# Two-layer token network with attention, expert mixture and routed feed-forward

A Trainium2 kernel in raw Bass, and a series of changes to it. Each change is traced through the code, then its result is given.

The kernel runs five stages one after another over 64 pairs of batch items, and keeps the hidden state of all pairs in `h_all` in SBUF. Each stage takes its own buffers from an `ExitStack` and runs one program for each engine it uses; the programs load its constants by DMA, do any one-time setup and loop over the pairs. All stages share one PSUM tensor. `each_pair` peels the first trips, runs the middle ones in `Fori` two at a time and drains the last, while `live(d)` opens the steps that work on pair t - d. Hand-overs between engines go through named semaphores, most of which count pairs in the loops, waited for with `after` or `wait_ge`. `end_stage` clears the semaphores and places a barrier over all engines before the next stage, and the last stage stores the result to `out`.

## The inputs

The reference program's inputs, by name, type and shape:

~~~text
x: float32 [128, 128, 64, 3]
L0_tok_ln0_g: float32 [192]
L0_tok_ln0_b: float32 [192]
L0_tok_ln1_g: float32 [128]
L0_tok_ln1_b: float32 [128]
L0_tok_conv1_w: float32 [128, 128, 5, 3]
L0_tok_conv1_b: float32 [128]
L0_tok_conv2_w: float32 [128, 128, 5, 2]
L0_tok_conv2_b: float32 [128]
L0_tok_conv3_w: float32 [256, 128, 5, 2]
L0_tok_conv3_b: float32 [256]
L0_tok_out_w: float32 [128, 64]
L0_tok_out_b: float32 [64]
L0_attn_conv_w: float32 [64, 64, 5]
L0_attn_conv_b: float32 [64]
L0_attn_sqrt_beta: float32 [1, 1, 64]
L0_attn_ln_w: float32 [64]
L0_attn_ln_b: float32 [64]
L0_attn_q_w: float32 [64, 64]
L0_attn_q_b: float32 [64]
L0_attn_k_w: float32 [64, 64]
L0_attn_k_b: float32 [64]
L0_attn_v_w: float32 [64, 64]
L0_attn_v_b: float32 [64]
L0_attn_out_w: float32 [64, 64]
L0_attn_out_b: float32 [64]
L0_attn_gammas: float32 [8, 1, 1]
L0_ffn_router_w: float32 [8, 64]
L0_ffn_w1: float32 [8, 64, 64]
L0_ffn_b1: float32 [8, 64]
L0_ffn_w2: float32 [8, 64, 64]
L0_ffn_b2: float32 [8, 64]
L1_attn_W_Q: float32 [256, 64]
L1_attn_W_K: float32 [64, 64]
L1_attn_W_V: float32 [64, 64]
L1_attn_wq: float32 [4, 64]
L1_attn_wk: float32 [64]
L1_attn_wv: float32 [64]
L1_attn_Wg0: float32 [64, 128]
L1_attn_bg0: float32 [64]
L1_attn_Wg1: float32 [64, 128]
L1_attn_bg1: float32 [64]
L1_attn_Wout: float32 [64, 128]
L1_attn_bout: float32 [64]
L1_ffn_route_id: int32 [64]
L1_ffn_Wi: float32 [128, 64]
L1_ffn_bi: float32 [128]
L1_ffn_Wr: float32 [2, 16, 128, 128]
L1_ffn_br: float32 [2, 16, 128]
L1_ffn_Ws: float32 [2, 1, 128, 128]
L1_ffn_bs: float32 [2, 1, 128]
L1_ffn_Wo: float32 [64, 128]
L1_ffn_bo: float32 [64]
~~~

## The kernel

This version passes the check below. Parts that the changes do not touch are left out, as marked.

~~~python
from contextlib import ExitStack
import concourse.bass as bass
import numpy as np
from concourse import mybir
F32 = mybir.dt.float32
BF16 = mybir.dt.bfloat16
I32 = mybir.dt.int32
ALU = mybir.AluOpType
ACT = mybir.ActivationFunctionType
AX_X = mybir.AxisListType.X
B, T, J, D = 128, 128, 64, 64
PAIRS = B // 2
HALF = T // 2
H0, DK = 8, 8
SL, SH = H0 * HALF, H0 * T
SA = SL + SH
NEXP = 8
NH1, C1, WIN, ROT = 4, 64, 16, 16
QB = 32
NBLK = 2 * T // QB
KW = QB + WIN
HID, NRT = 128, 16
EPS = 1e-5
def after(eng, sem, count):
    if isinstance(count, int) and count <= 0:
        return
    eng.wait_ge(sem, count)
# ... lines 28 to 32 left out
def each_pair(eng, depth, body):
    peel = max(2, depth + depth % 2)
    for t in range(peel):
        body(t, t % 2, lambda d, t=t: 0 <= t - d)
    with eng.Fori(peel, PAIRS - 1, 2) as i:
        body(i, 0, lambda d: True)
        body(i + 1, 1, lambda d: True)
    for t in range(PAIRS, PAIRS + depth):
        body(t, t % 2, lambda d, t=t: t - d < PAIRS)
def tower(nc, a, out):
    ctx = ExitStack()
    with ctx:
        def sb(name, shape, dt=F32, c=ctx):
            return c.enter_context(nc.sbuf_tensor(name, shape, dt))
        stage_sems = []
        def sem(name):
            stage_sems.append(nc.alloc_semaphore(name))
            return stage_sems[-1]
        def end_stage():
            nc.clear_and_free_semaphores(list(stage_sems))
            stage_sems.clear()
            nc.all_engine_barrier()
        psum = ctx.enter_context(nc.psum_tensor("psum", [128, 8, 512], F32))
        h_all = sb("h_all", [128, PAIRS, 2, D])
        ident = sb("ident", [128, 128])
        setup = sem("setup")
        st = Stage(nc, a, out, sb, sem, psum, h_all, ident)
        with nc.Block() as block:
            @block.sync
            def _(sp):
                sp.dma_start(ident[:], a["c_ident"]).then_inc(setup, 16)
                sp.wait_ge(setup, 16)
        with ExitStack() as c:
            token_stage(st, c)
        end_stage()
        with ExitStack() as c:
            distance_attention_stage(st, c)
        end_stage()
        with ExitStack() as c:
            mixture_stage(st, c)
        end_stage()
        with ExitStack() as c:
            window_attention_stage(st, c)
        end_stage()
        with ExitStack() as c:
            routed_stage(st, c)
class Stage:
    def __init__(self, nc, a, out, sb, sem, psum, h_all, ident):
        self.nc, self.a, self.out, self.sb, self.sem = nc, a, out, sb, sem
        self.psum, self.h_all, self.ident = psum, h_all, ident
def token_stage(st, c):
    nc, a, psum, h_all, ident = st.nc, st.a, st.psum, st.h_all, st.ident
    def sb(n, s, dt=F32):
        return st.sb(n, s, dt, c)
    def sem(n):
        return st.sem(n)
    w1 = sb("w1", [128, 15, 128])
    w2 = sb("w2", [128, 10, 128])
# ... lines 91 to 133 left out
    with nc.Block() as block:
        @block.sync
        def _(sp):
            for dst, src in consts:
                sp.dma_start(dst, src).then_inc(loaded, 16)
            def body(t, par, live):
                if live(0) and not (isinstance(t, int) and t >= PAIRS):
                    after(sp, scaled, t - 1)
                    sp.dma_start(xin[:, par], a["x"][bass.ds(2 * t, 2)].rearrange("g t k -> t g k")).then_inc(x_loaded[par], 16)
            each_pair(sp, 0, body)
        @block.gpsimd
        def _(pool):
            for buf in (cin1, cin2, cin3):
                pool.memset(buf[:], 0.0).then_inc(zeroed, 1)
            pool.memset(mv[:], 1.0).then_inc(zeroed, 1)
            pool.memset(ones[:], 1.0).then_inc(zeroed, 1)
# ... lines 150 to 223 left out
        def _(act):
            act.preload_act_table_set("natural_log_exp_and_others")
            act.wait_ge(loaded, 16 * len(consts))
            def body(t, par, live):
                q = 1 - par
                if live(6) if isinstance(t, int) and t >= PAIRS else True:
                    act.wait_ge(var_ready, t + 1)
                    act.activation(lnv[:], mv[:, :, 1], ACT.Ln, bias=EPS).then_inc(ln_done, 1)
                    act.wait_ge(ln_done, t + 1)
                    act.activation(rstd[:], lnv[:], ACT.Exp, scale=-0.5).then_inc(rstd_ready, 1)
                if live(1):
                    after(act, conv1_done, t)
                    after(act, normed, t - 0)
                    act.activation(y1[:, q], c1, ACT.Relu, bias=bias[:, 0:1]).then_inc(act1, 1)
                if live(3):
                    after(act, conv2_done, t - 2)
                    act.activation(y2[:, q], c2, ACT.Relu, bias=bias[:, 1:2]).then_inc(act2, 1)
                if live(7):
                    after(act, res_turned, t - 6)
                    after(act, projected, t - 8)
                    act.activation(resT[:, q].rearrange("p (s g t) -> p g s t", s=2, g=2),
                                   pT[:, 0:256].rearrange("p (g s t) -> p g s t", g=2, s=2), ACT.Copy).then_inc(resT_ready, 1)
                if live(5):
                    after(act, conv3_done, t - 4)
                    act.activation(y3[:, q, :, 0], c3[:, 0], ACT.Relu, bias=bias[:, 2:3])
                    act.activation(y3[:, q, :, 1], c3[:, 1], ACT.Relu, bias=bias[:, 3:4]).then_inc(act3, 1)
# ... lines 250 to 295 left out
def distance_attention_stage(st, c):
# ... lines 297 to 299 left out
    def sem(n):
        return st.sem("at_" + n)
# ... lines 302 to 318 left out
    QT = sb("QT", [128, 2, 2 * T])
    KT = sb("KT", [128, 2, 4, 2 * T])
    V9 = sb("V9", [128, 2, 2, H0, DK + 1])
    E = sb("E", [128, 2, SA])
    R = sb("R", [128, SA + 1])
    mx = sb("mx", [128, 2, 16])
    rT = sb("rT", [128, 16])
    PTL, PTH = sb("PTL", [64, H0, 128]), sb("PTH", [128, H0, 128])
# ... lines 327 to 331 left out
    S = psum[:, 0:3].rearrange("p b n -> p (b n)")
    X, Y = psum[:, 3], psum[:, 4]
    O = X[:, 0:288].rearrange("p (n g e) -> p n g e", g=2, e=DK + 1)
    loaded, zeroed, g_step, fold, fold_mm = (sem(n) for n in ("loaded", "zeroed", "g_step", "fold", "fold_mm"))
    names = """h_copied stats1 var1 ln1 rstd1 x_ready x_turned xT_ready conv_done stats2 var2 ln2 rstd2 hid_ready
               hid_turned hT_ready q_done q_ready k_done k_ready v_done v_ready s_done max1 x1_ready e1_ready
               scan_done recip1 dist1 d_ready ln_d exp_d eff_ready s2_done max2 x2_ready p_ready pt_turned pt_ready pv_done
               recip2 rs_ready att_ready a_turned aT_ready out_done h_written""".split()
    s = {n: sem(n) for n in names}
    consts = [(convw[:], a["a_conv"]), (beta[:], a["a_beta"].partition_broadcast(65)), (wraw[:], a["a_w"]), (lnw[:], a["a_lnw"]),
              (lnb_sel[:], a["a_lnb"]), (wo[:], a["a_wo"]), (gam[:], a["a_gam"].partition_broadcast(128)), (posg[:], a["c_pos"]),
              (cont[:], a["c_cont"].partition_broadcast(128)), (maskl[:], a["c_maskl"]), (maskh[:], a["c_maskh"]),
              (identb[:], a["c_identb"]), (rowm[:], a["c_rowm"])]
    def parts(ap):
        return (ap[:, 0:SL].rearrange("p (h k) -> p h k", h=H0), ap[:, SL:SA].rearrange("p (h k) -> p h k", h=H0))
    def spread(col, k):
        return col.unsqueeze(2).to_broadcast([128, H0, k])
    with nc.Block() as block:
        @block.sync
        def _(sp):
            for dst, src in consts:
                sp.dma_start(dst, src).then_inc(loaded, 16)
        @block.gpsimd
        def _(pool):
# ... lines 356 to 362 left out
        def _(dve):
            def carry():
                dve.tensor_copy(scrap[:], ident[:, 0:1])
            dve.wait_ge(loaded, 16 * len(consts))
            dve.wait_ge(zeroed, 8)
            n = [0]
            def link(ins):
                n[0] += 1
                ins.then_inc(fold, 1)
                dve.wait_ge(fold, n[0])
            link(dve.tensor_tensor(bsq[:], beta[:], beta[:], ALU.mult))
            link(dve.tensor_scalar(omb[:], bsq[:], -1.0, 1.0, ALU.mult, ALU.add))
            link(dve.tensor_scalar(opb[:], bsq[:], 1.0, None, ALU.add))
            link(dve.tensor_tensor(convw[:], convw[:], omb[:].unsqueeze(1).to_broadcast([65, 5, D]), ALU.mult))
            link(dve.tensor_tensor(diag[:], ident[0:64, 0:64], opb[0:64], ALU.mult))
            link(dve.tensor_tensor(convw[0:64, 4], convw[0:64, 4], diag[:], ALU.add))
            dve.wait_ge(fold_mm, 1)
            link(dve.scalar_tensor_tensor(out=waug[:, 0:512], in0=wraw[:, 0:512], scalar=lnw[:, 0:1], in1=X[0:65, 0:512],
                                          op0=ALU.mult, op1=ALU.add))
            link(dve.scalar_tensor_tensor(out=waug[:, 512:576], in0=wraw[:, 512:576], scalar=lnw[:, 0:1], in1=Y[0:65, 0:64],
                                          op0=ALU.mult, op1=ALU.add))
            link(dve.tensor_scalar(waug[:, 0:256], waug[:, 0:256], float(DK) ** -0.5, None, ALU.mult))
            dve.wait_ge(g_step, 3)
            link(dve.scalar_tensor_tensor(out=gsq[:], in0=gam[:], scalar=0.0, in1=gtmp[:], op0=ALU.max, op1=ALU.add))
# ... lines 387 to 389 left out
            def body(t, par, live):
                q = 1 - par
                if live(2):
# ... lines 393 to 397 left out
                    after(dve, s["recip2"], t - 1)
                    dve.tensor_tensor(rs[:], rs[:], rowm[:], ALU.mult).then_inc(s["rs_ready"], 1)
                    after(dve, s["rs_ready"], t - 1)
                    for g in range(2):
# ... lines 402 to 415 left out
                if live(0):
                    dve.tensor_copy(hcur[:], h_all[:, bass.ds(t, 1)].rearrange("p u s d -> p (u s) d")).then_inc(s["h_copied"], 1)
                    after(dve, s["h_copied"], t + 1)
                    for k in range(2):
# ... lines 420 to 429 left out
                if live(1):
                    after(dve, s["e1_ready"], t)
                    dve.tensor_tensor_scan(R[:, 0:SA][:, ::-1], cont[:, ::-1], E[:, q, ::-1], 0.0, ALU.mult, ALU.add).then_inc(s["scan_done"], 1)
                    after(dve, s["scan_done"], t)
                    for k, ap in enumerate(parts(R)):
# ... lines 435 to 472 left out
        def _(act):
# ... lines 474 to 477 left out
            act.wait_ge(g_step, 1)
            act.activation(gtmp[:], gtmp[:], ACT.Exp, scale=-1.0).then_inc(g_step, 1)
            act.wait_ge(g_step, 2)
            act.activation(gtmp[:], gtmp[:], ACT.Ln, bias=1.0).then_inc(g_step, 1)
            def body(t, par, live):
                q = 1 - par
                if live(1):
                    after(act, s["x1_ready"], t)
                    act.activation(E[:, q], E[:, q], ACT.Exp).then_inc(s["e1_ready"], 1)
                if live(0):
                    after(act, s["var1"], t + 1)
                    act.activation(lnv[:, 0:2], mv[:, 0:2, 1], ACT.Ln, bias=EPS).then_inc(s["ln1"], 1)
                    after(act, s["ln1"], t + 1)
                    act.activation(rstd[:, 0:2], lnv[:, 0:2], ACT.Exp, scale=-0.5).then_inc(s["rstd1"], 1)
                    after(act, s["x_turned"], t + 1)
                    act.activation(xT[0:64, :, 4:4 + T].rearrange("p g (s t) -> p s g t", s=2),
# ... lines 494 to 500 left out
                if live(0):
                    after(act, s["var2"], t + 1)
                    act.activation(lnv[:, 2:4], mv[:, 2:4, 1], ACT.Ln, bias=1e-12).then_inc(s["ln2"], 1)
                    after(act, s["ln2"], t + 1)
                    act.activation(rstd[:, 2:4], lnv[:, 2:4], ACT.Exp, scale=-0.5).then_inc(s["rstd2"], 1)
                if live(1):
                    after(act, s["ln_d"], t)
                    act.activation(E[:, q], E[:, q], ACT.Exp, scale=0.5).then_inc(s["exp_d"], 1)
                    after(act, s["exp_d"], t)
                    act.activation(E[:, q], E[:, q], ACT.Exp, scale=-1.0).then_inc(s["eff_ready"], 1)
                if live(0):
                    after(act, s["hid_turned"], t + 1)
# ... lines 513 to 525 left out
                if live(1):
                    after(act, s["x2_ready"], t)
                    act.activation(E[:, q], E[:, q], ACT.Exp).then_inc(s["p_ready"], 1)
                    for r in range(4):
                        after(act, s["pt_turned"], (t - 1) * 4 + r + 1)
# ... lines 531 to 536 left out
            each_pair(act, 2, body)
        @block.tensor
        def _(pe):
            def carry(bank=X):
                pe.matmul(bank[:, 511:512], identb[:], identb[:, 0:1], start=True, stop=True)
            pe.wait_ge(loaded, 16 * len(consts))
            pe.wait_ge(zeroed, 8)
            pe.matmul(X[0:65, 0:512], lnb_sel[:], wraw[0:64, 0:512], start=True, stop=True)
            pe.matmul(Y[0:65, 0:64], lnb_sel[:], wraw[0:64, 512:576], start=True, stop=True).then_inc(fold_mm, 1)
            pe.wait_ge(fold, 13)
            def body(t, par, live):
                q = 1 - par
                if live(1):
                    after(pe, s["k_ready"], t)
                    after(pe, s["s2_done"], t - 1)
                    pe.matmul(S[:, 0:512], identb[:], maskl[:], start=True, stop=False, skip_group_check=True)
                    for b in (1, 2):
                        pe.matmul(S[:, 512 * b:512 * b + 512], identb[:], maskh[:], start=True, stop=False, skip_group_check=True)
                    for h in range(H0):
                        for k, base, w in ((0, HALF * h, HALF), (1, SL + T * h, T)):
# ... lines 557 to 624 left out
def mixture_stage(st, c):
# ... lines 626 to 628 left out
    def sem(n):
        return st.sem("moe_" + n)
    NP = NEXP // 2
# ... lines 632 to 640 left out
    G = sb("G", [128, NP, 2 * T])
# ... lines 642 to 649 left out
    with nc.Block() as block:
        @block.sync
        def _(sp):
            for dst, src in consts:
                sp.dma_start(dst, src).then_inc(loaded, 16)
        @block.vector
        def _(dve):
# ... lines 657 to 659 left out
            def body(t, par, live):
                q = 1 - par
                if live(0):
                    dve.tensor_copy(hcur[:], h_all[:, bass.ds(t, 1)].rearrange("p u s d -> p (u s) d")).then_inc(s["h_copied"], 1)
                    after(dve, s["h_copied"], t + 1)
                    for k in range(2):
# ... lines 666 to 722 left out
        def _(act):
            act.wait_ge(loaded, 16 * len(consts))
            def body(t, par, live):
                q = 1 - par
                if live(0):
                    act.preload_act_table_set("natural_log_exp_and_others")
                    after(act, s["var1"], t + 1)
                    act.activation(lnv[:], mv[:, :, 1], ACT.Ln, bias=EPS).then_inc(s["ln1"], 1)
                    after(act, s["ln1"], t + 1)
                    act.activation(rstd[:], lnv[:], ACT.Exp, scale=-0.5).then_inc(s["rstd1"], 1)
                    after(act, s["t_turned"], t + 1)
                    act.activation(xT[:], pX[:, 0:256], ACT.Copy).then_inc(s["xT_ready"], 1)
                    after(act, s["d_done"], t + 1)
                    act.activation(e12[:], d12[:], ACT.Exp).then_inc(s["e_done"], 1)
                    after(act, s["w_turned"], t + 1)
                    act.activation(tokT[:, par], pW[:, 0:256], ACT.Copy).then_inc(s["tokT_ready"], 1)
                    after(act, s["up_done"], t + 1)
                    after(act, s["down_done"], t)
                    for k in range(2):
                        i = act.activation(G[:, 2 * k:2 * k + 2].rearrange("p e n -> p (e n)"), pH[:, k], ACT.Gelu)
                    i.then_inc(s["gelu_done"], 1)
            each_pair(act, 1, body)
# ... lines 745 to 747 left out
            def body(t, par, live):
                q = 1 - par
                if live(0):
                    after(pe, s["t_ready"], t + 1)
                    after(pe, s["lg_ready"], t)
                    for k in range(2):
                        i = pe.transpose(pX[:, 128 * k:128 * k + 128], tok[:, k], ident[:])
                    i.then_inc(s["t_turned"], 1)
                if live(1):
                    after(pe, s["g_ready"], t)
                    after(pe, s["h_written"], t - 1)
                    for k in range(2):
                        n = slice(128 * k, 128 * k + 128)
                        pe.matmul(pY[:, 64 * k:64 * k + 64], tokT[:, q, n], b2[:], start=True, stop=False)
                        for e in range(NP):
                            i = pe.matmul(pY[:, 64 * k:64 * k + 64], G[:, e, n], w2[:, e], start=False, stop=e == NP - 1)
                    i.then_inc(s["down_done"], 1)
                if live(0):
                    after(pe, s["xT_ready"], t + 1)
                    for k in range(2):
                        i = pe.matmul(pX[:, 8 * k:8 * k + 8], xT[:, 128 * k:128 * k + 128], router[:], start=True, stop=True)
                    i.then_inc(s["logits"], 1)
                    after(pe, s["lg_ready2"], t + 1)
                    after(pe, s["tokT_ready"], t)
                    for k in range(2):
                        i = pe.transpose(pW[:, 128 * k:128 * k + 128], tok[:, k], ident[:])
                    i.then_inc(s["w_turned"], 1)
                    after(pe, s["tokT_ready"], t + 1)
                    after(pe, s["gelu_done"], t)
                    for e in range(NP):
                        i = pe.matmul(pH[:, e // 2, 256 * (e % 2):256 * (e % 2) + 256], w1[:, e], tokT[:, par], start=True, stop=True)
                    i.then_inc(s["up_done"], 1)
                    for e in range(NP):
                        i = pe.matmul(pC[:, e // 2, 256 * (e % 2):256 * (e % 2) + 256], sel[:, e], tokT[:, par], start=True, stop=True)
                    i.then_inc(s["cb_done"], 1)
            each_pair(pe, 1, body)
def window_attention_stage(st, c):
# ... lines 785 to 787 left out
    def sem(n):
        return st.sem("wa_" + n)
    NG = NH1 + 2
    W = NG * C1
    PIECES = [(0, 0, 16, 0, 32), (1, 0, 0, 16, 48), (2, 0, 0, 48, 16), (2, 1, 16, 0, 32), (3, 1, 0, 16, 48)]
# ... lines 793 to 803 left out
    QT, KT = sb("QT", [C1, NBLK, NH1, QB]), sb("KT", [C1, 2, WIN + T])
    mx, P0 = sb("mx", [128, NBLK]), sb("P0", [128, NBLK, KW])
    PZ, PT = sb("PZ", [128, len(PIECES), 2, 192]), sb("PT", [128, len(PIECES) * 2, 128])
    rs, os = sb("rs", [128, NBLK]), sb("os", [128, NBLK * C1 + 64])
    OT = sb("OT", [65, 2, NH1, 128])
    stats, mv, lnv, rstd = sb("stats", [128, 2, 6]), sb("mv", [128, 2, 2]), sb("lnv", [128, 2]), sb("rstd", [128, 2])
    scrap = sb("scrap", [128, 1])
    p0, pQ, p3, pP, pO = psum[:, 0], psum[:, 1:3], psum[:, 3], psum[:, 4:6], psum[:, 6:8]
    osb = os[:, 0:NBLK * C1].rearrange("p (n c) -> p n c", n=NBLK)
    names = """h_copied stats1 var1 ln1 rstd1 x_ready x_turned xT_ready qkv_done sq_done ms_done lnms_done rn_done n_done w_done
               r_done rope_ready q_turned k_turned q_ready k_ready s_done max_done p0_ready pz_ready p_turned p_ready pv_done
               rs_done os_done ro_done os_ready o_turned OT_ready out_done h_written""".split()
    s = {n: sem(n) for n in names}
    loaded, zeroed, fold, fold_mm = sem("loaded"), sem("zeroed"), sem("fold"), sem("fold_mm")
    consts = [(wqkv[:], a["w_qkv"]), (wn[:], a["w_norm"].partition_broadcast(128)), (cosq[:], a["c_cosq"]), (sinq[:], a["c_sinq"]),
              (coso[:], a["c_coso"]), (sino[:], a["c_sino"]), (mask[:], a["c_maskw"]), (identb[:], a["c_identb"]),
              (wg[:], a["w_g"]), (wo4[:], a["w_o"]), (mrow[:], a["w_bout"])]
    with nc.Block() as block:
        @block.sync
        def _(sp):
            for dst, src in consts:
                sp.dma_start(dst, src).then_inc(loaded, 16)
        @block.gpsimd
        def _(pool):
            for k, (buf, v) in enumerate(((x[:], 0.0), (qkv[:, :, :, W:W + 1], 1.0), (KT[:], 0.0), (PZ[:], 0.0), (os[:], 0.0), (OT[64:65], 1.0))):
                pool.memset(buf, v).then_inc(zeroed, 1)
                pool.wait_ge(zeroed, k + 1)
        @block.vector
        def _(dve):
            def carry():
                dve.tensor_copy(scrap[:], ident[:, 0:1])
            dve.wait_ge(loaded, 16 * len(consts))
            dve.wait_ge(zeroed, 6)
            dve.wait_ge(fold_mm, 1)
            dve.tensor_tensor(mw[:], p0[0:65, 0:256].rearrange("p (h d) -> p h d", h=NH1), mrow[:], ALU.add).then_inc(fold, 1)
            def rotate(v, cos, sin, tmp, sign, sem_mul, sem_out, n):
                x1, x2 = v[:, :, C1 - ROT:C1:2], v[:, :, C1 - ROT + 1:C1:2]
                for o, (u, w) in zip(tmp, ((x1, cos), (x2, sin), (x1, sin), (x2, cos))):
                    i = dve.tensor_tensor(o[:], u, w[:], ALU.mult)
                i.then_inc(sem_mul, 1)
                after(dve, sem_mul, n)
                dve.tensor_tensor(x1, tmp[0][:], tmp[1][:], ALU.subtract if sign > 0 else ALU.add)
                i = dve.tensor_tensor(x2, tmp[3][:], tmp[2][:], ALU.add if sign > 0 else ALU.subtract)
                i.then_inc(sem_out, 1)
            def body(t, par, live):
# ... lines 849 to 862 left out
                if live(0):
                    dve.tensor_copy(hcur[:], h_all[:, bass.ds(t, 1)].rearrange("p u s d -> p (u s) d")).then_inc(s["h_copied"], 1)
                    after(dve, s["h_copied"], t + 1)
                    for k in range(2):
# ... lines 867 to 872 left out
                if live(1):
# ... lines 874 to 877 left out
                    after(dve, s["pz_ready"], t - 1)
                    dve.tensor_tensor(P0[:], sc, mx[:].unsqueeze(2).to_broadcast([128, NBLK, KW]), ALU.subtract).then_inc(s["p0_ready"], 1)
                if live(0):
                    after(dve, s["rstd1"], t + 1)
# ... lines 882 to 885 left out
                    after(dve, s["sq_done"], t + 1)
                    dve.tensor_reduce(ms[:], sq[:].rearrange("p k (g c) -> p (k g) c", c=C1), AX_X, ALU.add).then_inc(s["ms_done"], 1)
                if live(2):
                    after(dve, s["out_done"], t - 1)
                    hv = h_all[:, bass.ds(t - 2, 1)].rearrange("p u s d -> p (u s) d")
                    dve.tensor_tensor(hv, p0[:, 0:128].rearrange("p (s d) -> p s d", s=2), hv, ALU.add).then_inc(s["h_written"], 1)
                if live(0):
# ... lines 893 to 912 left out
                    for k in range(2):
                        g = slice(NG * k, NG * k + NG)
                        vk = v[:, k, 0:W].rearrange("p (g c) -> p g c", g=NG)
                        dve.tensor_tensor(vk[:, :, C1 - ROT:C1:2], rt[0][:, g], rt[1][:, g], ALU.subtract)
                        i = dve.tensor_tensor(vk[:, :, C1 - ROT + 1:C1:2], rt[2][:, g], rt[3][:, g], ALU.add)
                    i.then_inc(s["rope_ready"], 1)
            each_pair(dve, 2, body)
        @block.scalar
        def _(act):
            act.preload_act_table_set("natural_log_exp_and_others")
            act.wait_ge(loaded, 16 * len(consts))
            act.wait_ge(zeroed, 6)
            def body(t, par, live):
                if live(0):
                    after(act, s["var1"], t + 1)
                    act.activation(lnv[:], mv[:, :, 1], ACT.Ln, bias=EPS).then_inc(s["ln1"], 1)
                    after(act, s["ln1"], t + 1)
                    act.activation(rstd[:], lnv[:], ACT.Exp, scale=-0.5).then_inc(s["rstd1"], 1)
                if live(1):
                    after(act, s["p0_ready"], t)
                    after(act, s["p_turned"], (t - 1) * 3)
                    for n, (kind, _, w0, k0, w) in enumerate(PIECES):
                        b = 4 * (kind // 2) + kind % 2
                        i = act.activation(PZ[:, n, :, k0:k0 + w], P0[:, b:b + 3:2, w0:w0 + w], ACT.Exp, scale=C1 ** -0.5)
                    i.then_inc(s["pz_ready"], 1)
                if live(0):
                    after(act, s["x_turned"], t + 1)
                    act.activation(xT[:], p0[0:64, 0:256], ACT.Copy).then_inc(s["xT_ready"], 1)
                if live(2):
                    after(act, s["o_turned"], t - 1)
                    for k in range(2):
                        i = act.activation(OT[0:64, k].rearrange("p h (n q) -> p n h q", n=4), pP[0:64, k].rearrange("p (n h q) -> p n h q", n=4, h=NH1), ACT.Copy)
                    i.then_inc(s["OT_ready"], 1)
                if live(0):
                    after(act, s["qkv_done"], t + 1)
                    for k in range(2):
                        i = act.activation(sq[:, k], pQ[:, k, 0:W], ACT.Square)
                    i.then_inc(s["sq_done"], 1)
                    after(act, s["ms_done"], t + 1)
                    act.activation(lnms[:], ms[:], ACT.Ln, bias=1e-8, scale=1.0 / C1).then_inc(s["lnms_done"], 1)
                    after(act, s["lnms_done"], t + 1)
                    act.activation(rn[:], lnms[:], ACT.Exp, scale=-0.5).then_inc(s["rn_done"], 1)
                    after(act, s["q_turned"], t + 1)
                    for k in range(2):
                        i = act.activation(QT[:, 4 * k:4 * k + 4].rearrange("p n h q -> p h n q"), pQ[0:64, k].rearrange("p (h n q) -> p h n q", h=NH1, n=4), ACT.Copy)
                    i.then_inc(s["q_ready"], 1)
                    after(act, s["k_turned"], t + 1)
                    act.activation(KT[:, :, WIN:].rearrange("p g (k t) -> p k g t", k=2), p3[0:64, 0:256].rearrange("p (k g t) -> p k g t", k=2, g=2), ACT.Copy)\
                       .then_inc(s["k_ready"], 1)
                if live(1):
                    for r in range(3):
                        after(act, s["p_turned"], (t - 1) * 3 + r + 1)
                        w = 4 if r < 2 else 2
                        act.activation(PT[:, 4 * r:4 * r + w].rearrange("p m n -> p (m n)"), pP[:, r % 2, 0:128 * w], ACT.Copy).then_inc(s["p_ready"], 1)
            each_pair(act, 2, body)
        @block.tensor
        def _(pe):
            pe.wait_ge(loaded, 16 * len(consts))
            pe.wait_ge(zeroed, 6)
            for h in range(NH1):
                i = pe.matmul(p0[0:65, 64 * h:64 * h + 64], wg[:, h], wo4[:, h // 2], start=True, stop=True)
            i.then_inc(fold_mm, 1)
            pe.wait_ge(fold, 1)
            def body(t, par, live):
                q = 1 - par
                if live(1):
                    after(pe, s["q_ready"], t)
                    after(pe, s["k_ready"], t)
                    pe.matmul(p3[:, 0:NBLK * KW], identb[:], mask[:], start=True, stop=False, skip_group_check=True)
                    for n in range(NBLK):
                        k, g, b = n // 4, n // 2 % 2, n % 2
                        i = pe.matmul(p3[:, KW * n:KW * n + KW], QT[:, n].rearrange("p h q -> p (h q)"), KT[:, g, 64 * k + 32 * b:64 * k + 32 * b + KW],
                                      start=False, stop=True, skip_group_check=True)
                    i.then_inc(s["s_done"], 1)
# ... lines 987 to 1038 left out
            each_pair(pe, 2, body)
def routed_stage(st, c):
    nc, a, psum, h_all, ident, out = st.nc, st.a, st.psum, st.h_all, st.ident, st.out
    def sb(n, s, dt=F32):
        return st.sb("rf_" + n, s, dt, c)
    def sem(n):
        return st.sem("rf_" + n)
# ... lines 1046 to 1064 left out
    with nc.Block() as block:
        @block.sync
        def _(sp):
            for dst, src in consts:
                sp.dma_start(dst, src).then_inc(loaded, 16)
            sp.wait_ge(fold, 6)
            def body(t, par, live):
                q = 1 - par
                if live(0):
                    after(sp, s["weff_ready"], t - 1)
                    n = sp.value_load(rx[0:1, bass.ds(t, 1)], min_val=0, max_val=NRT)
                    sp.dma_start(wsel[:, par].rearrange("p l n -> p (l n)"), a["r_wr"][bass.ds(n, 1)].rearrange("e p n -> (e p) n")).then_inc(w_loaded[par], 16)
            each_pair(sp, 0, body)
        @block.gpsimd
        def _(pool):
            for k, (buf, v) in enumerate(((x[:], 0.0), (ones[:], 1.0))):
                pool.memset(buf, v).then_inc(zeroed, 1)
                pool.wait_ge(zeroed, k + 1)
            pool.wait_ge(fold, 7)
            def body(t, par, live):
                after(pool, s["fin_ready"], t + 1)
                for g in range(2):
                    pool.dma_start(out[bass.ds(2 * t + g, 1)].rearrange("b (s t) d -> t (b s) d", s=2), fin[64 * g:64 * g + 64, par]).then_inc(stored[par], 16)
            each_pair(pool, 0, body)
            for k in range(2):
                pool.wait_ge(stored[k], 32 * PAIRS // 2)
        @block.vector
        def _(dve):
# ... lines 1093 to 1096 left out
            n = [0]
            def link(ins):
                n[0] += 1
                ins.then_inc(fold, 1)
                dve.wait_ge(fold, n[0])
            link(dve.tensor_copy(rf[:], ri[:]))
            link(dve.tensor_scalar(rv[:], rf[:], 0.0, None, ALU.is_ge))
# ... lines 1104 to 1108 left out
            def body(t, par, live):
                q = 1 - par
                if live(0):
                    after(dve, w_loaded[par], count16(t, par))
                    after(dve, s["H3_ready"], t - 1)
                    dve.tensor_tensor(weff[:, par], wsel[:, par], ws[:], ALU.add).then_inc(s["weff_ready"], 1)
                    after(dve, s["x_ready"], t)
                    dve.tensor_copy(hcur[:], h_all[:, bass.ds(t, 1)].rearrange("p u s d -> p (u s) d")).then_inc(s["h_copied"], 1)
                    after(dve, s["h_copied"], t + 1)
                    for k in range(2):
                        i = dve.bn_stats(stats[:, k], hcur[:, k])
                    i.then_inc(s["stats1"], 1)
                    after_all(dve, carry, (s["stats1"], t + 1))
                    for k in range(2):
                        i = dve.bn_aggr(mv[:, k], stats[:, k])
                    i.then_inc(s["var1"], 1)
                    after(dve, s["rstd1"], t + 1)
                    after(dve, s["x_turned"], t)
                    for k in range(2):
                        i = dve.tensor_scalar(x[:, k, 0:D], hcur[:, k], mv[:, k, 0:1], rstd[:, k:k + 1], ALU.subtract, ALU.mult)
                    i.then_inc(s["x_ready"], 1)
                if live(2):
                    after(dve, s["out_done"], t - 1)
                    if not isinstance(t, int) or t >= 4:
                        after(dve, stored[par], count16(t - 4, par) * 2)
                    dve.tensor_tensor(fin[:, par], pO[:, 0:128].rearrange("p (s d) -> p s d", s=2),
                                      h_all[:, bass.ds(t - 2, 1)].rearrange("p u s d -> p (u s) d"), ALU.add).then_inc(s["fin_ready"], 1)
            each_pair(dve, 2, body)
        @block.scalar
        def _(act):
            act.preload_act_table_set("natural_log_exp_and_others")
            act.wait_ge(loaded, 16 * len(consts))
            def body(t, par, live):
                q = 1 - par
                if live(0):
                    after(act, s["var1"], t + 1)
                    act.activation(lnv[:], mv[:, :, 1], ACT.Ln, bias=EPS).then_inc(s["ln1"], 1)
                    after(act, s["ln1"], t + 1)
                    act.activation(rstd[:], lnv[:], ACT.Exp, scale=-0.5).then_inc(s["rstd1"], 1)
                if live(1):
                    after(act, s["l1_done"], t)
                    act.activation(H2[:], pB[:, 0:256], ACT.Relu, bias=weff[:, q, 0, HID:HID + 1]).then_inc(s["H2_ready"], 1)
                if live(0):
                    after(act, s["x_turned"], t + 1)
                    act.activation(xT[:], pX[0:64, 0:256], ACT.Copy).then_inc(s["xT_ready"], 1)
                if live(1):
                    after(act, s["l2_done"], t)
                    after(act, s["out_done"], t - 1)
                    act.activation(H3[:], pC[:, 0:256], ACT.Relu, bias=weff[:, q, 1, HID:HID + 1]).then_inc(s["H3_ready"], 1)
                if live(0):
                    after(act, s["in_done"], t + 1)
                    act.activation(H1[:, par], pA[:, 0:256], ACT.Relu, bias=bi[:]).then_inc(s["H1_ready"], 1)
# ... lines 1161 to 1165 left out
            def body(t, par, live):
                q = 1 - par
                if live(1):
                    after(pe, s["H1_ready"], t)
                    after(pe, s["weff_ready"], t)
                    pe.matmul(pB[:, 0:256], weff[:, q, 0, 0:HID], H1[:, q], start=True, stop=True).then_inc(s["l1_done"], 1)
                if live(0):
                    after(pe, s["x_ready"], t + 1)
                    for k in range(2):
                        i = pe.transpose(pX[:, 128 * k:128 * k + 128], x[:, k], ident[:])
                    i.then_inc(s["x_turned"], 1)
                if live(1):
                    after(pe, s["H2_ready"], t)
                    pe.matmul(pC[:, 0:256], weff[:, q, 1, 0:HID], H2[:], start=True, stop=True).then_inc(s["l2_done"], 1)
                if live(0):
                    after(pe, s["xT_ready"], t + 1)
                    pe.matmul(pA[:, 0:256], wi[:], xT[:], start=True, stop=True).then_inc(s["in_done"], 1)
                if live(1):
                    after(pe, s["H3_ready"], t)
                    after(pe, s["fin_ready"], t - 1)
                    for k in range(2):
                        pe.matmul(pO[:, 64 * k:64 * k + 64], H3[:, 128 * k:128 * k + 128], wo[:], start=True, stop=False)
                        i = pe.matmul(pO[:, 64 * k:64 * k + 64], ones[:], bo[:], start=False, stop=True)
                    i.then_inc(s["out_done"], 1)
            each_pair(pe, 2, body)
def _host_constants(i):
    import ml_dtypes
    f = {k: np.asarray(v) for k, v in i.items()}
    r = {}
    r["x"] = np.ascontiguousarray(f["x"].reshape(B, T, J * 3))
    r["w1"] = np.ascontiguousarray(f["L0_tok_conv1_w"].transpose(1, 2, 3, 0).reshape(T, 15, T))
    r["w2"] = np.ascontiguousarray(f["L0_tok_conv2_w"].transpose(1, 2, 3, 0).reshape(T, 10, T))
    r["w3"] = np.ascontiguousarray(f["L0_tok_conv3_w"].transpose(1, 2, 3, 0).reshape(T, 10, 2 * T))
    r["conv_bias"] = np.stack([f["L0_tok_conv1_b"], f["L0_tok_conv2_b"], f["L0_tok_conv3_b"][:T], f["L0_tok_conv3_b"][T:]], axis=1)
    r["ln0"] = np.stack([f[k].reshape(J, 3).T for k in ("L0_tok_ln0_g", "L0_tok_ln0_b")])
    r["ln1"] = np.stack([f[k].reshape(J, 2).T for k in ("L0_tok_ln1_g", "L0_tok_ln1_b")])
    r["ln1c"] = np.stack([f["L0_tok_ln1_g"], f["L0_tok_ln1_b"]], axis=1)
    r["out_w"], r["out_b"] = f["L0_tok_out_w"], f["L0_tok_out_b"]
# ... lines 1204 to 1214 left out
    r["a_w"] = w
    r["a_lnw"] = np.concatenate([f["L0_attn_ln_w"], np.ones(1, np.float32)])[:, None]
    r["a_lnb"] = np.concatenate([np.zeros((64, 64), np.float32), f["L0_attn_ln_b"][:, None]], axis=1)
    r["a_wo"] = np.concatenate([f["L0_attn_out_w"].T, f["L0_attn_out_b"][None]], axis=0)
    r["a_gam"] = f["L0_attn_gammas"].reshape(H0)
    qh, kk = np.arange(HALF)[:, None], np.arange(T)[None]
    low = np.where(kk[:, :HALF] <= qh, qh - kk[:, :HALF], -1)
    high = np.where(kk <= qh + HALF, qh + HALF - kk, -1)
    both = np.concatenate([np.tile(low, (2, H0)), np.tile(high, (2, H0))], axis=1)
    r["c_pos"] = np.maximum(both, 0).astype(np.float32)
    masked = np.where(both < 0, -1e30, 0.0).astype(ml_dtypes.bfloat16)
    r["c_maskl"], r["c_maskh"] = masked[:, :SL], masked[:, SL:SL + 512]
    cont = np.ones(SA, np.float32)
    cont[HALF - 1:SL:HALF] = 0
    cont[SL + T - 1::T] = 0
    r["c_cont"] = cont
    r["c_identb"] = np.eye(128).astype(ml_dtypes.bfloat16)
    rowm = np.ones((128, 16), np.float32)
    rowm[0::64, 0:8] = 0
    r["c_rowm"] = rowm
    w1 = np.zeros((128, NEXP // 2, 128), np.float32)
    w2 = np.zeros((128, NEXP // 2, D), np.float32)
    sel = np.zeros((128, NEXP // 2, 128), np.float32)
    for e in range(NEXP):
        w1[:64, e // 2, 64 * (e % 2):64 * (e % 2) + 64] = f["L0_ffn_w1"][e]
        w1[64, e // 2, 64 * (e % 2):64 * (e % 2) + 64] = f["L0_ffn_b1"][e]
# ... lines 1241 to 1252 left out
    r["w_qkv"] = np.concatenate([f["L1_attn_W_Q"].T, f["L1_attn_W_K"].T, f["L1_attn_W_V"].T], axis=1)
    r["w_norm"] = np.concatenate([f["L1_attn_wq"].reshape(-1), f["L1_attn_wk"], f["L1_attn_wv"]])
    p = np.arange(128)
    theta = 10000.0 ** (-2.0 * np.arange(ROT // 2) / ROT)
    tq = (p % 64)[:, None] + 64 * np.repeat(np.arange(2), NH1 + 2)[None]
    n = np.arange(NBLK)
    to = (p % QB)[:, None] + (64 * (n // 4) + QB * (n % 2))[None]
    for name, tt in (("q", tq), ("o", to)):
        ang = (tt[:, :, None].astype(np.float32) * theta[None, None].astype(np.float32)).astype(np.float32)
        r["c_cos" + name], r["c_sin" + name] = np.cos(ang).astype(np.float32), np.sin(ang).astype(np.float32)
    key = to[:, :, None] - (p % QB)[:, None, None] - WIN + np.arange(KW)[None, None]
    ok = (key <= to[:, :, None]) & (key >= to[:, :, None] - (WIN - 1)) & (key >= 0)
    r["c_maskw"] = np.where(ok, 0.0, -1e30).reshape(128, NBLK * KW).astype(ml_dtypes.bfloat16)
    wg = np.zeros((C1, NH1, 65), np.float32)
    for h in range(NH1):
        w = f[f"L1_attn_Wg{h // 2}"]
        wg[:, h, :64] = w[:, 64 * (h % 2):64 * (h % 2) + 64]
        if h % 2 == 0:
            wg[:, h, 64] = f[f"L1_attn_bg{h // 2}"]
    r["w_g"] = wg
    r["w_o"] = f["L1_attn_Wout"].T.reshape(2, 64, D).transpose(1, 0, 2)
    bout = np.zeros((65, NH1, D), np.float32)
    bout[64, 0] = f["L1_attn_bout"]
    r["w_bout"] = bout
    wr = np.zeros((NRT + 1, 128, 2, HID + 1), np.float32)
    wr[:NRT, :, :, :HID] = f["L1_ffn_Wr"].transpose(1, 3, 0, 2)
    wr[:NRT, :, :, HID] = f["L1_ffn_br"].transpose(1, 2, 0)
    r["r_wr"] = wr.reshape(NRT + 1, 128, 2 * (HID + 1))
    r["r_ws"] = np.concatenate([f["L1_ffn_Ws"][:, 0].transpose(2, 0, 1), f["L1_ffn_bs"][:, 0].T[:, :, None]], axis=2)
    eye = np.zeros((128, 2, HID + 1), np.float32)
    eye[:, :, :HID] = np.eye(HID)[:, None]
    r["c_eye"] = eye
    r["r_wi"], r["r_bi"] = f["L1_ffn_Wi"].T, f["L1_ffn_bi"][:, None]
    r["r_wo"], r["r_bo"] = f["L1_ffn_Wo"].T, f["L1_ffn_bo"][None]
    r["r_route"] = f["L1_ffn_route_id"][None]
    r["c_ident"] = np.eye(128, dtype=np.float32)
    return {k: np.ascontiguousarray(v) for k, v in r.items()}
def kernel(**inputs):
    import numpy as _np
    import concourse.bacc as _bacc
    from concourse import mybir as _mybir
    from concourse.bass_utils import run_bass_kernel_spmd as _run
    nc = _bacc.Bacc("TRN2", target_bir_lowering=False, num_devices=1)
    host = _host_constants(inputs)
    arrays, args = {}, {}
    for name, v in host.items():
        arrays[f"in_{name}_dram"] = v
        args[name] = nc.dram_tensor(f"in_{name}_dram", v.shape, _mybir.dt.from_np(v.dtype), kind="ExternalInput").ap()
    out = nc.dram_tensor("out_0_dram", (B, T, D), F32, kind="ExternalOutput").ap()
    tower(nc, args, out)
    r = _run(nc, [arrays], core_ids=[0])
    return r.results[0]["out_0_dram"]
~~~

## The check

Each version is built for the chip and then run in the instruction-level simulator with its race detector on. The run must end, and the outputs must be finite and agree with the reference within bounds. A version can fail by a data race (a PSUM bank conflict among them), a semaphore race, a deadlock, NaN or inf, wrong values, a read of memory that it has not written, or a refusal by the build. The simulator fills memory that was never written with NaN and refuses most reads of bytes that still belong to an earlier tile.

## Change 1, to the kernel above

~~~diff
--- before.py
+++ after.py
@@ -340,8 +340,8 @@
     s = {n: sem(n) for n in names}
     consts = [(convw[:], a["a_conv"]), (beta[:], a["a_beta"].partition_broadcast(65)), (wraw[:], a["a_w"]), (lnw[:], a["a_lnw"]),
               (lnb_sel[:], a["a_lnb"]), (wo[:], a["a_wo"]), (gam[:], a["a_gam"].partition_broadcast(128)), (posg[:], a["c_pos"]),
-              (cont[:], a["c_cont"].partition_broadcast(128)), (maskl[:], a["c_maskl"]), (maskh[:], a["c_maskh"]),
-              (identb[:], a["c_identb"]), (rowm[:], a["c_rowm"])]
+              (cont[:], a["c_cont"].partition_broadcast(128)), (E[:, 0, 0:512], a["c_maskl"]), (E[:, 0, 512:1024], a["c_maskh"]),
+              (rowm[:], a["c_rowm"])]
     def parts(ap):
         return (ap[:, 0:SL].rearrange("p (h k) -> p h k", h=H0), ap[:, SL:SA].rearrange("p (h k) -> p h k", h=H0))
     def spread(col, k):
@@ -370,6 +370,9 @@
                 n[0] += 1
                 ins.then_inc(fold, 1)
                 dve.wait_ge(fold, n[0])
+            link(dve.tensor_copy(maskl[:], E[:, 0, 0:512]))
+            link(dve.tensor_copy(maskh[:], E[:, 0, 512:1024]))
+            link(dve.tensor_copy(identb[:], ident[:]))
             link(dve.tensor_tensor(bsq[:], beta[:], beta[:], ALU.mult))
             link(dve.tensor_scalar(omb[:], bsq[:], -1.0, 1.0, ALU.mult, ALU.add))
             link(dve.tensor_scalar(opb[:], bsq[:], 1.0, None, ALU.add))
@@ -543,7 +546,7 @@
             pe.wait_ge(zeroed, 8)
             pe.matmul(X[0:65, 0:512], lnb_sel[:], wraw[0:64, 0:512], start=True, stop=True)
             pe.matmul(Y[0:65, 0:64], lnb_sel[:], wraw[0:64, 512:576], start=True, stop=True).then_inc(fold_mm, 1)
-            pe.wait_ge(fold, 13)
+            pe.wait_ge(fold, 16)
             def body(t, par, live):
                 q = 1 - par
                 if live(1):
@@ -816,7 +819,7 @@
     s = {n: sem(n) for n in names}
     loaded, zeroed, fold, fold_mm = sem("loaded"), sem("zeroed"), sem("fold"), sem("fold_mm")
     consts = [(wqkv[:], a["w_qkv"]), (wn[:], a["w_norm"].partition_broadcast(128)), (cosq[:], a["c_cosq"]), (sinq[:], a["c_sinq"]),
-              (coso[:], a["c_coso"]), (sino[:], a["c_sino"]), (mask[:], a["c_maskw"]), (identb[:], a["c_identb"]),
+              (coso[:], a["c_coso"]), (sino[:], a["c_sino"]), (sq[:, 0], a["c_maskw"]),
               (wg[:], a["w_g"]), (wo4[:], a["w_o"]), (mrow[:], a["w_bout"])]
     with nc.Block() as block:
         @block.sync
@@ -834,6 +837,8 @@
                 dve.tensor_copy(scrap[:], ident[:, 0:1])
             dve.wait_ge(loaded, 16 * len(consts))
             dve.wait_ge(zeroed, 6)
+            dve.tensor_copy(mask[:], sq[:, 0]).then_inc(fold, 1)
+            dve.tensor_copy(identb[:], ident[:]).then_inc(fold, 1)
             dve.wait_ge(fold_mm, 1)
             dve.tensor_tensor(mw[:], p0[0:65, 0:256].rearrange("p (h d) -> p h d", h=NH1), mrow[:], ALU.add).then_inc(fold, 1)
             def rotate(v, cos, sin, tmp, sign, sem_mul, sem_out, n):
@@ -1189,7 +1194,6 @@
                     i.then_inc(s["out_done"], 1)
             each_pair(pe, 2, body)
 def _host_constants(i):
-    import ml_dtypes
     f = {k: np.asarray(v) for k, v in i.items()}
     r = {}
     r["x"] = np.ascontiguousarray(f["x"].reshape(B, T, J * 3))
@@ -1222,13 +1226,12 @@
     high = np.where(kk <= qh + HALF, qh + HALF - kk, -1)
     both = np.concatenate([np.tile(low, (2, H0)), np.tile(high, (2, H0))], axis=1)
     r["c_pos"] = np.maximum(both, 0).astype(np.float32)
-    masked = np.where(both < 0, -1e30, 0.0).astype(ml_dtypes.bfloat16)
+    masked = np.where(both < 0, -1e30, 0.0).astype(np.float32)
     r["c_maskl"], r["c_maskh"] = masked[:, :SL], masked[:, SL:SL + 512]
     cont = np.ones(SA, np.float32)
     cont[HALF - 1:SL:HALF] = 0
     cont[SL + T - 1::T] = 0
     r["c_cont"] = cont
-    r["c_identb"] = np.eye(128).astype(ml_dtypes.bfloat16)
     rowm = np.ones((128, 16), np.float32)
     rowm[0::64, 0:8] = 0
     r["c_rowm"] = rowm
@@ -1262,7 +1265,7 @@
         r["c_cos" + name], r["c_sin" + name] = np.cos(ang).astype(np.float32), np.sin(ang).astype(np.float32)
     key = to[:, :, None] - (p % QB)[:, None, None] - WIN + np.arange(KW)[None, None]
     ok = (key <= to[:, :, None]) & (key >= to[:, :, None] - (WIN - 1)) & (key >= 0)
-    r["c_maskw"] = np.where(ok, 0.0, -1e30).reshape(128, NBLK * KW).astype(ml_dtypes.bfloat16)
+    r["c_maskw"] = np.where(ok, 0.0, -1e30).reshape(128, NBLK * KW).astype(np.float32)
     wg = np.zeros((C1, NH1, 65), np.float32)
     for h in range(NH1):
         w = f[f"L1_attn_Wg{h // 2}"]
~~~

The masks are loaded as float32 into `E` and `sq`, copied by the vector engine into `maskl`, `maskh` and `mask`, and both `identb` buffers are copied from `ident`. Two things are to be checked: whether the window stage's `pe.wait_ge(fold, 1)` orders `mask`, `identb` and `mw` before their readers, and whether `sq[:, 0]` is copied out before `ACT.Square` overwrites it.

In the window stage three vector instructions now increment `fold`: the `mask` copy, the `identb` copy and the `mw` add. A count of 1 covers `mask` alone. The matmul that reads `identb[:], mask[:]` stands under `live(1)` and first issues at t = 1, after `q_ready` reaches 1. The scalar engine adds that only after `ms_done` at 1, given by a `tensor_reduce` behind all three on the vector queue. The Trainium skill's PSUM page calls that queue strict FIFO. `mw` pairs with `OT`, whose rows 0 to 63 are first filled under `live(2)`, so the same wait covers it. The add also reads `p0`, which the transposes counted by `x_turned` overwrite; they take the `x` that the vector engine prepares in its loop, behind the add.

`sq[:, 0]` and `c_maskw` are both 384 wide, `W` and `NBLK * KW`. The load is one of ten that `loaded` counts, and the vector engine waits for all 160. `ACT.Square` follows the scalar engine's wait on `var1`, the count for `mv`, whose statistics come from `hcur`. `dve.tensor_copy(hcur[:], ...)` stands behind both copies, so `sq[:, 0]` is read out first.

In the distance stage three linked copies are added, and the tensor engine's count moves from 13 to 16 with them.

Verdict: it passes the check.

Result: the version passed the check.

## Change 2, to the kernel above

This one passes the check and is taken as given; a later change starts from it.

~~~diff
--- before.py
+++ after.py
@@ -65,17 +65,30 @@
         with ExitStack() as c:
             token_stage(st, c)
         end_stage()
-        with ExitStack() as c:
-            distance_attention_stage(st, c)
-        end_stage()
-        with ExitStack() as c:
-            mixture_stage(st, c)
-        end_stage()
-        with ExitStack() as c:
-            window_attention_stage(st, c)
-        end_stage()
-        with ExitStack() as c:
-            routed_stage(st, c)
+        if a["stop"] >= 2:
+            with ExitStack() as c:
+                distance_attention_stage(st, c)
+            end_stage()
+        if a["stop"] >= 3:
+            with ExitStack() as c:
+                mixture_stage(st, c)
+            end_stage()
+        if a["stop"] >= 4:
+            with ExitStack() as c:
+                window_attention_stage(st, c)
+            end_stage()
+        if a["stop"] >= 5:
+            with ExitStack() as c:
+                routed_stage(st, c)
+        if a["stop"] < 5:
+            dbg = sem("dbg")
+            with nc.Block() as block:
+                @block.sync
+                def _(sp):
+                    for u in range(PAIRS):
+                        for g in range(2):
+                            sp.dma_start(out[2 * u + g].rearrange("(s t) d -> t s d", s=2), h_all[64 * g:64 * g + 64, u]).then_inc(dbg, 16)
+                    sp.wait_ge(dbg, 16 * 128)
 class Stage:
     def __init__(self, nc, a, out, sb, sem, psum, h_all, ident):
         self.nc, self.a, self.out, self.sb, self.sem = nc, a, out, sb, sem
@@ -1287,6 +1300,7 @@
     r["r_route"] = f["L1_ffn_route_id"][None]
     r["c_ident"] = np.eye(128, dtype=np.float32)
     return {k: np.ascontiguousarray(v) for k, v in r.items()}
+STOP = 5
 def kernel(**inputs):
     import numpy as _np
     import concourse.bacc as _bacc
@@ -1298,6 +1312,7 @@
     for name, v in host.items():
         arrays[f"in_{name}_dram"] = v
         args[name] = nc.dram_tensor(f"in_{name}_dram", v.shape, _mybir.dt.from_np(v.dtype), kind="ExternalInput").ap()
+    args["stop"] = STOP
     out = nc.dram_tensor("out_0_dram", (B, T, D), F32, kind="ExternalOutput").ap()
     tower(nc, args, out)
     r = _run(nc, [arrays], core_ids=[0])
~~~

## Change 3, on top of change 1

~~~diff
--- before.py
+++ after.py
@@ -927,6 +927,7 @@
             act.preload_act_table_set("natural_log_exp_and_others")
             act.wait_ge(loaded, 16 * len(consts))
             act.wait_ge(zeroed, 6)
+            act.wait_ge(fold, 2)
             def body(t, par, live):
                 if live(0):
                     after(act, s["var1"], t + 1)
@@ -977,7 +978,7 @@
             for h in range(NH1):
                 i = pe.matmul(p0[0:65, 64 * h:64 * h + 64], wg[:, h], wo4[:, h // 2], start=True, stop=True)
             i.then_inc(fold_mm, 1)
-            pe.wait_ge(fold, 1)
+            pe.wait_ge(fold, 3)
             def body(t, par, live):
                 q = 1 - par
                 if live(1):
~~~

In the window stage the scalar engine now waits for `fold` to reach 2 before its loop, and the tensor engine's wait on `fold` goes from 1 to 3. Two things are to be checked: whether `fold` at 2 means that the read of `sq[:, 0]` has ended before `ACT.Square` writes there, and whether `fold` can reach 3 with `mask`, `identb` and `mw` all written.

On the vector engine the window stage issues `dve.tensor_copy(mask[:], sq[:, 0])`, `dve.tensor_copy(identb[:], ident[:])`, `dve.wait_ge(fold_mm, 1)` and then the `mw` add. Each of the three carries `.then_inc(fold, 1)`. The Trainium skill's PSUM page states that such an update fires when its instruction completes and that the vector queue is strict FIFO. A count of 2 therefore means that both copies have ended. `act.wait_ge(fold, 2)` stands ahead of the scalar engine's loop, so every `ACT.Square` comes after the read of `sq[:, 0]`.

The copies need `loaded` at 160 and `zeroed` at 6, which the sync and gpsimd programs supply without waiting for `fold`. The add also needs `fold_mm`, which the last of the four setup matmuls increments ahead of `pe.wait_ge(fold, 3)`. No wait leads back to itself, so `fold` reaches 3. Only three setup instructions raise it that far, one each, and at 3 `mask`, `identb` and `mw` are written and `p0` has been read.

Verdict: it passes the check.

Result: the version passed the check.

## Change 4, on top of change 2

~~~diff
--- before.py
+++ after.py
@@ -946,7 +946,7 @@
                     after(act, s["p_turned"], (t - 1) * 3)
                     for n, (kind, _, w0, k0, w) in enumerate(PIECES):
                         b = 4 * (kind // 2) + kind % 2
-                        i = act.activation(PZ[:, n, :, k0:k0 + w], P0[:, b:b + 3:2, w0:w0 + w], ACT.Exp, scale=C1 ** -0.5)
+                        i = act.activation(PZ[:, n, :, k0:k0 + w], P0[:, b:b + 3:2, w0:w0 + w], ACT.Exp)
                     i.then_inc(s["pz_ready"], 1)
                 if live(0):
                     after(act, s["x_turned"], t + 1)
~~~

The `ACT.Exp` activation that fills `PZ` from `P0` in the window stage no longer passes `scale=C1 ** -0.5`. Two things are to be checked: whether the scores in `P0` already carry the factor `C1 ** -0.5` that the reference applies, and whether the exponentials in `PZ` stay finite, with masked entries at zero, under the new argument.

`QT` and `KT` are filled by `ACT.Copy` without a scale, and the score matmul adds their product to the mask. On the host, `w_qkv` and `w_norm` are plain concatenations of the weights. `rn` is `ms / C1 + 1e-8` to the power -0.5, the factor of a root-mean-square norm over 64 channels, and holds no attention factor. `P0` is the score minus `mx`. The removed argument, 64 ** -0.5 = 0.125, was thus where the factor entered in the version it starts from, whose results agree with the reference.

Finiteness holds. `mx` is the row maximum, so unmasked entries of `P0` are at most 0 and their exponentials at most 1, while a masked entry near -1e30 gives 0.

The values do not hold. Without the factor each weight becomes its former eighth power. A key 8 below the maximum had weight e^-1, about 0.37, and now has e^-8, about 0.0003. The change differs from key to key, so dividing by the row sum cannot remove it. The attention is far sharper than the reference's, and the wrong result goes through `h_all` into the output.

Verdict: it gives wrong values.

Result: the version gave wrong values.

~~~text
output 0 (128, 128, 64): relative error 5.489e-02 (under 2e-2 is asked for); farthest at (81, 20, 36): 1.7905755043029785 for 0.07755845785140991
~~~

## Change 5, to the kernel above

~~~diff
--- before.py
+++ after.py
@@ -370,6 +370,9 @@
                 n[0] += 1
                 ins.then_inc(fold, 1)
                 dve.wait_ge(fold, n[0])
+            link(dve.tensor_copy(maskl[:], E[:, 0, 0:512]))
+            link(dve.tensor_copy(maskh[:], E[:, 0, 512:1024]))
+            link(dve.tensor_copy(identb[:], ident[:]))
             link(dve.tensor_tensor(bsq[:], beta[:], beta[:], ALU.mult))
             link(dve.tensor_scalar(omb[:], bsq[:], -1.0, 1.0, ALU.mult, ALU.add))
             link(dve.tensor_scalar(opb[:], bsq[:], 1.0, None, ALU.add))
~~~

Three linked vector copies are added at the head of the distance stage's setup, writing `maskl` and `maskh` from `E[:, 0]` and `identb` from `ident`. Two things are to be checked: whether `pe.wait_ge(fold, 13)` still covers every linked result that the tensor engine uses, and whether `E[:, 0, 0:1024]` holds the mask values when the copies read it.

With the three copies ahead, the links number as follows: copies 1 to 3, `bsq`, `omb` and `opb` 4 to 6, `convw`, `diag` and `convw[0:64, 4]` 7 to 9, the three `waug` results 10 to 12, `gsq` 13. `link` waits for each count before the next instruction. At `pe.wait_ge(fold, 13)` the copies' targets and the `convw` and `waug` results above are therefore written. Any link in the lines left out after `gsq` falls beyond that wait.

The thirteen entries of `consts` still load `a["c_maskl"]` into `maskl[:]` and `a["c_maskh"]` into `maskh[:]`; none of them names `E`. `E` is the score buffer of the loop: its data belong to the steps under `live(1)`, where the scalar engine takes `E[:, q]` after `x1_ready`. The first linked instruction, `link(dve.tensor_copy(maskl[:], E[:, 0, 0:512]))`, comes before the vector engine's loop has begun. It reads bytes of `E` that this stage has not written and that last belonged to token-stage buffers, released when that stage's `ExitStack` closed. On a chip the copies would replace the loaded masks with those leftovers.

Verdict: it reads memory that it has not written, or goes out of bounds.

Result: the version read memory that it had not written, or went out of bounds.

~~~text
RuntimeError: Attempt to read data for sbuf tensor at_E (id: 65) accessed memory that's potentially conflicting with
  - cin3 (line 46, 
~~~
